# A change to a kernel

A Trainium2 kernel in raw Bass. Each change is traced through the code before it is run; then its result is given, and at the end why.

## The inputs

The reference program's inputs, by name, type and shape:

~~~text
x: float32 [2, 1024, 256]
ctx_1024: float32 [2, 154, 256]
mask_1x1xSxS2_bk1: bool [1, 1, 1024, 154]
L0_xattn_Wq: float32 [256, 1024]
L0_xattn_bq: float32 [1024]
L0_xattn_Wk: float32 [256, 1024]
L0_xattn_bk: float32 [1024]
L0_xattn_Wv: float32 [256, 1024]
L0_xattn_bv: float32 [1024]
L0_xattn_Wo: float32 [1024, 256]
L0_xattn_bo: float32 [256]
L0_ffn_norm_g: float32 [256]
L0_ffn_norm_b: float32 [256]
L0_ffn_slot_g: float32 [256]
L0_ffn_slot_b: float32 [256]
L0_ffn_scale: float32 [1]
L0_ffn_slot_embeds: float32 [16, 64, 256]
L0_ffn_Wg: float32 [16, 256, 512]
L0_ffn_bg: float32 [16, 512]
L0_ffn_Wu: float32 [16, 256, 512]
L0_ffn_bu: float32 [16, 512]
L0_ffn_Wd: float32 [16, 512, 256]
L0_ffn_bd: float32 [16, 256]
~~~

## The kernel

This version passes the check below. Parts that the changes do not touch are left out, as marked.

~~~python
from contextlib import ExitStack
import concourse.bass as bass
from concourse import mybir
P = 128
F32 = mybir.dt.float32
F32R = mybir.dt.float32r
BF16 = mybir.dt.bfloat16
U8 = mybir.dt.uint8
ALU = mybir.AluOpType
ACT = mybir.ActivationFunctionType
AX = mybir.AxisListType.X
EPS = 1e-5
MASKED = -1e30
FAR = 3e38
NS, NT, NA = 3, 2, 3
WK, WV, WQ, WO = range(4)
LOW_DVE = ((WK, 0), (WK, 1), (WQ, 0))
PROLOGUE = [
    ("cT", 0), ("zeros", 0), ("warm", 4), ("zeros", 1), ("split", WK, 0), ("LN", 0), ("cT", 1), ("bk",),
    ("split", WQ, 0), ("K", 0), ("XN", 0), ("warm", 4), ("K", 1), ("xT", 0, 0), ("xT", 0, 1), ("mask",),
    ("split", WK, 1), ("Q", 0, 0), ("K", 2), ("zeros", 3), ("split", WV, 0),
]
EARLY = {
    ("Q", 1, 0): [("K", 4)],
    ("R", 0, 1): [("split", WQ, 1), ("K", 6), ("cT4",), ("V", 0, 0, 0), ("K", 7), ("V", 0, 0, 1), ("split", WV, 1)],
    ("LN", 1): [("VH", 0, 0), ("VL", 0, 0)],
    ("Q", 2, 1): [("VH", 0, 1), ("V", 1, 0, 0), ("VL", 0, 1)],
    ("S", 1, 1, 1): [("V", 1, 0, 1)],
    ("R", 1, 1): [("VH", 1, 0), ("VL", 1, 0), ("V", 1, 1, 0), ("V", 1, 1, 1), ("V", 0, 1, 0)],
    ("S", 2, 0, 1): [("VH", 1, 1), ("VL", 1, 1)],
    ("S", 3, 1, 0): [("split", WO, 0)],
    ("S", 0, 0, 1): [("zeros", 2), ("K", 5)],
    ("S", 4, 0, 0): [("split", WO, 1)],
    ("Q", 2, 0): [("V", 0, 1, 1)],
    ("XN", 1): [("XB", 0)],
    ("Q", 1, 1): [("K", 3)],
    ("S", 0, 0, 0): [("Q", 0, 1)],
}
STEP = "R1 S00 S01 PV0 T0 LN R0 PV1 Q0 XN S10 Q1 T2 S11 T1 xT0 Y0 xT1 Y1"
LATER_DVE = {
    "R": 3.5, "T": 0.5, "SB": 2, "SA": 2, "PV": 1, "XN": -1, ("K", 2): -1, ("Q", 0, 0): -2, ("VL", 0, 0): 3,
    ("K", 5): 1, ("VH", 0, 0): 3, ("K", 1): -3, ("K", 4): -1, "xT1": -1, ("VL", 1, 1): -3, "S10": -2,
    ("split", WO, 1): -1,
}
LATER_ACT = {
    "S": 3.5, "Q": 0.5, "seT": -1, "T": 0.5, "PV0": -1, ("K", 1): -3, "S10": 4.5, "S01": 4.5, "T1": -0.5,
    ("V", 0, 0, 0): -1, "Y0": -3, ("cT", 0): 2, ("XB", 0): 1, "LN": -1, ("Q", 0, 1): 2, "xT0": -1,
    ("XN", 0): -2, ("VL", 0, 0): -2, "T0": -1.5, "xT1": -2,
}
LATER_POOL = {
    "R1": 1, "SA": -0.5, "S10": -1, "T1": 5, "Q0": 1, "SB": -2, ("zeros", 0): -3, "PV1": 3, "Q1": 1, "XN": -3,
    "xT1": -0.5, "T0": 2, "Y1": -2,
}
N2_AT = 19
A_LATE = 2
SLOTS_HEAD = [('H', 0), ('MX', 1, 0), ('H', 1), ('D', 0), ('MX', 1, 1), ('MB', 1, 0)]
LATER_SLOTS_ACT = {('E', 0): 4, ('E', 1): 4, ('E', 2): 7}
LATER_SLOTS_DVE = {'L': 1, 'A': 4}
LATER_SLOTS_POOL = {'E': 1.5}
LATER_EXPERTS_ACT = {'C': 2}
LATER_EXPERTS_DVE = {'HT': -2, 'GU': -1}
STORE_LAG = 3
PASSES = ((0, 0), (1, 0), (0, 1))
LEFT_LAST = ((0, 0), (0, 1), (1, 0))
# ... lines 65 to 69 left out
        now, nxt, last, before = n < steps, n + 1 < steps, 1 <= n <= steps, n >= 2
# ... lines 71 to 84 left out
def part(ev):
    return {"S": lambda: f"S{ev[2]}{ev[3]}", "T": lambda: f"T{ev[2]}", "Q": lambda: f"Q{ev[2]}",
            "PV": lambda: f"PV{ev[2]}", "R": lambda: f"R{ev[2]}", "Y": lambda: f"Y{ev[2]}",
            "xT": lambda: f"xT{ev[2]}"}.get(ev[0], lambda: ev[0])()
def later(order, by):
    at = [i + by.get(ev, by.get(part(ev), by.get(ev[0], 0))) for i, ev in enumerate(order)]
    return [order[i] for i in sorted(range(len(order)), key=lambda i: (at[i], i))]
def in_order(order, *numbers):
    for no in numbers:
        kept = [no[ev] for ev in order if ev in no]
        assert kept == sorted(kept), "an engine's events leave the order of the counts that it raises"
def program(nc, io):
    x, ctx, mask = io["x"], io["ctx_1024"], io["mask_1x1xSxS2_bk1"]
    Wq, bq, Wk, bk = (io["L0_xattn_" + n] for n in ("Wq", "bq", "Wk", "bk"))
# ... lines 99 to 103 left out
    B, N, D = x.shape
    SK = ctx.shape[1]
    DM = Wq.shape[1]
    DH = 64
    E, SLOTS, _ = slot_embeds.shape
    F = Wg.shape[2]
    KD = D // P
    TILES = B * N // P
    TB = N // P
    GROUPS = TILES // 2
    PAIRS = DM // P
    QUADS = PAIRS // 2
    TAIL = SK - P
    PK = 2 * SK
    T4 = 4 * TAIL
    ES = E * SLOTS
    ST = ES // P
    FT = F // P
    DN = D + 2
# ... lines 123 to 125 left out
    for ev in attention_schedule(GROUPS, QUADS):
# ... lines 127 to 130 left out
        at = (t + 1) * len(tail) // ST
# ... lines 132 to 134 left out
    for k, ev in enumerate(norms):
# ... lines 136 to 143 left out
    LAST_K, LAST_V = [[ev for ev in first if ev[0] == kind][-1] for kind in ("K", "V")]
# ... lines 145 to 172 left out
    acc_no, t_no, s_no, high_no, v_no, tail_no = {}, {}, {}, {}, {}, {}
    for ev in prologue + attention + logits + slots + experts + combine:
        if ev[0] in ("cT", "K", "V", "xT", "Q", "PV", "Y", "seT", "x2T", "MX", "MB", "D", "sT", "HT", "EO", "CO"):
# ... lines 176 to 182 left out
        if ev[0] in ("cT", "K", "xT", "Q", "PV", "seT", "x2T", "sT", "HT"):
# ... lines 184 to 192 left out
    def sb(stack, name, shape, dt=F32):
        return stack.enter_context(nc.sbuf_tensor(name, shape, dt))
    def halves(stack, name, shape):
        return [sb(stack, name + "_high", shape, F32R), sb(stack, name + "_low", shape, F32R)]
    def weight_halves(stack, name, shape):
        high = sb(stack, name + "_high", shape, F32R)
        at = -(-nc.sbuf_base // 32) * 32
        low = sb(stack, name + "_low", shape, F32R)
        return [high, low, nc.alloc_sbuf_tensor_at(name + "_raw", shape, F32, offset=at)]
    def sem(name):
        return top.enter_context(nc.semaphore(name))
# ... lines 204 to 207 left out
    gain = sb(top, "gain", [P, D])
    shift = sb(top, "shift", [P, D])
    eps = sb(top, "eps", [P, 2])
    mhalf = sb(top, "mhalf", [P, ST])
    mv2 = sb(top, "mv2", [P, TILES, 2])
    rstd2 = sb(top, "rstd2", [P, TILES])
    neg_amax = sb(top, "neg_amax", [P, TILES])
    csum = sb(top, "csum", [P, TILES])
    crec = sb(top, "crec", [P, TILES])
    wkq = weight_halves(top, "wkq", [P, KD, DM])
    room = -(-nc.sbuf_base // 32) * 32
    att = ExitStack()
    kbd = sb(att, "kbd", [P, B, 2, PAIRS, PK], F32R)
    def small(name, half, at, shape, dt=F32):
        return nc.alloc_sbuf_tensor_at(name, shape, dt, offset=room + 4 * (half * PAIRS * PK + at))
    bo_b = sb(att, "bo_b", [P, D])
    bq_c = sb(att, "bq_c", [P, PAIRS])
    bk_c = sb(att, "bk_c", [P, PAIRS])
    bv_c = sb(att, "bv_c", [P, PAIRS])
    maskb = sb(att, "maskb", [P, TB, SK], BF16)
    wvo = weight_halves(att, "wvo", [P, 2 * DM])
    wv = [w[:, :].rearrange("p (k n) -> p k n", k=KD) for w in wvo]
    wo = [w[:, :].rearrange("p (k n) -> p k n", k=PAIRS) for w in wvo]
    vm = halves(att, "vm", [P, B, PAIRS, 3 * DH])
    vt = halves(att, "vt", [T4, B, QUADS, 4 * DH])
    xn = sb(att, "xn", [P, 2, D])
    bst = sb(att, "bst", [P, 2, 6])
    bmv = sb(att, "bmv", [P, 2, 2])
# ... lines 236 to 238 left out
    nmin = sb(att, "nmin", [P, 2, 2, 2, 2])
# ... lines 240 to 242 left out
    qT = halves(att, "qT", [P, 2, 2, 2 * P])
    expo = sb(att, "expo", [P, 2, 2, 2, 2, SK])
# ... lines 245 to 251 left out
    cT = halves(pro, "cT", [P, KD, B, SK])
    cT4 = halves(pro, "cT4", [P, KD, B, 4, TAIL])
    v_f = sb(pro, "v_f", [T4, 2, 4 * DH])
    quad_mask = sb(pro, "quad_mask", [T4, 4, DH])
# ... lines 256 to 277 left out
    at = (ST + 1) * D
# ... lines 279 to 290 left out
    RAW = 6
    w_raw = sb(ex, "w_raw", [P, RAW, 1024])
    BW = 2 * F + D
# ... lines 294 to 310 left out
    ps = top.enter_context(nc.psum_tensor("ps", [P, 8, 512], F32))
    def acc(no):
        return ps[:, NS + NT + no % NA, :]
    def exp_of(n):
        return ps[:, 2 * (n % 2):2 * (n % 2) + 2, :].rearrange("p c (t n) -> p (c t) n", n=P)
    d_ctx, d_bk, d_x, d_x_rest, d_small, d_bo, d_mask, d_gain, d_se = (sem(s) for s in (
        "d_ctx", "d_bk", "d_x", "d_x_rest", "d_small", "d_bo", "d_mask", "d_gain", "d_se"))
    d_w = [[sem(f"d_w{w}_first"), sem(f"d_w{w}_second")] for w in ("k", "v", "q", "o")]
    d_raw = [sem(f"d_raw{i}") for i in range(RAW)]
    d_bias = sem("d_bias")
    d_lst = sem("d_lst")
    d_lld = [sem(f"d_lld{i}") for i in range(3)]
    d_out = [sem(f"d_out{i}") for i in range(2)]
    const_pool, const_dve, mask_ready = sem("const_pool"), sem("const_dve"), sem("mask_ready")
    zeros_ready, bk_ready = sem("zeros_ready"), sem("bk_ready")
    acc_full, acc_high, acc_free = sem("acc_full"), sem("acc_high"), sem("acc_free")
    split_high = [sem(f"w{w}_high") for w in ("k", "v", "q", "o")]
    split_low = [sem(f"w{w}_low") for w in ("k", "v", "q", "o")]
    v_high, vt_high, v_low, vm_zeros = sem("v_high"), sem("vt_high"), sem("v_low"), sem("vm_zeros")
    cT4_ready = sem("cT4_ready")
    var_ready, rstd_ready, xn_ready, xbo_ready = sem("var_ready"), sem("rstd_ready"), sem("xn_ready"), sem("xbo_ready")
    s_full, s_min, s_exp = sem("s_full"), sem("s_min"), sem("s_exp")
    recip_ready, norm_ready = sem("recip_ready"), sem("norm_ready")
    t_full, t_high, t_free = sem("t_full"), sem("t_high"), sem("t_free")
    mv2_ready, rstd2_ready = sem("mv2_ready"), sem("rstd2_ready")
    dve_step, pool_step = sem("dve_step"), sem("pool_step")
    se_stats, se_var, se_rstd, se_ready = sem("se_stats"), sem("se_var"), sem("se_rstd"), sem("se_ready")
    x2_centered, x2_ready, x2_high, x2_low = sem("x2_centered"), sem("x2_ready"), sem("x2_high"), sem("x2_low")
    l_full, l_ready, amax_ready, colmax_ready = sem("l_full"), sem("l_ready"), sem("amax_ready"), sem("colmax_ready")
# ... lines 340 to 346 left out
    ATT_END = acc_no[("Y", GROUPS - 1, 1)] + 1
    SLOTS_END = acc_no[("sT", B * ST - 1)] + 1
    def wait_used(eng, ev):
        eng.wait_ge(acc_free, acc_no[ev] + 1)
    def wait_high(eng, ev):
        eng.wait_ge(acc_high, high_no[ev] + 1)
    def wait_done(eng, ev):
        eng.wait_ge(acc_full, acc_no[ev] + 1)
    def low_made(e, w):
        if w == 0:
            return (first_low, e + 1) if e < 2 else (gate_low, e - 1)
        return (up_low if w == 1 else down_low), e + 1
    def weight_piece(e, w):
        return [(w_gu[s][:, e % 2, w] if w < 2 else w_d[s][:, e % 2]) for s in range(2)]
    def weight_half(i, c):
        parts = [wk, wvo, wkq, wvo][i]
        if parts is wvo:
            parts = [w[:, :].rearrange("p (k n) -> p k n", k=KD) for w in parts]
        return [w[:, :, c * 512:(c + 1) * 512] for w in parts]
    def key_blocks(p, src):
        keys = src[:, 0:B * SK].rearrange("p (b s) -> p b s", b=B)
        return [(slice(0, DH), slice(0, SK), keys[0:DH]), (slice(DH, P), slice(SK, PK), keys[DH:P])]
    def keys_over(eng):
        wait_done(eng, LAST_K)
        eng.wait_ge(mask_ready, 1)
    def values_over(eng):
        wait_done(eng, LAST_V)
        eng.wait_ge(v_low, 2 * B)
    block = top.enter_context(nc.Block())
    @block.sync
    def _(sp):
        sp.dma_start(ctx_main[:], ctx[:, 0:P].rearrange("b p d -> p b d")).then_inc(d_ctx, 16)
        sp.dma_start(ctx_tail[:], ctx[:, P:SK].rearrange("b p d -> p b d")).then_inc(d_ctx, 16)
        weights = [w.rearrange("(k p) n -> p k n", p=P) for w in (Wk, Wv, Wq)]
        def load_half(i, c):
            sp.dma_start(weight_half(i, c)[2], weights[i][:, :, c * 512:(c + 1) * 512]).then_inc(d_w[i][c], 16)
        load_half(WK, 0)
        sp.dma_start(bk_c[:], bk.rearrange("(m p) -> p m", p=P)).then_inc(d_bk, 16)
        x_t = x.rearrange("b (t p) d -> p (b t) d", p=P)
        sp.dma_start(x1[:, 0:2], x_t[:, 0:2]).then_inc(d_x, 16)
# ... lines 387 to 399 left out
        sp.dma_start(wo[2], Wo.rearrange("(k p) n -> p k n", p=P)).then_inc(d_w[WO][0], 16)
        sp.wait_ge(s_full, s_no[("S", GROUPS // B * QUADS - 1, 1, 1)] + 1)
        sp.dma_start(se[:], slot_embeds.rearrange("(t e) s d -> (e s) t d", e=P // SLOTS)).then_inc(d_se, 16)
        sp.dma_start(sg_b[:], slot_g.unsqueeze(0).to_broadcast([P, D])).then_inc(d_se, 16)
# ... lines 404 to 413 left out
        for bias, at in ((bg, 0), (bu, F), (bd, 2 * F)):
            sp.dma_start(b_raw[:, at:at + bias.shape[1]], bias).then_inc(d_bias, 16)
        for i, (e, w) in enumerate(pieces):
            if i >= RAW:
# ... lines 418 to 423 left out
        out_t = out.rearrange("b (t p) d -> p (b t) d", p=P)
        sp.wait_ge(acc_free, SLOTS_END)
        for i in range(TILES + STORE_LAG):
            if i < TILES:
# ... lines 428 to 437 left out
    def _(pool):
        steps = [0]
        def link(ins):
            steps[0] += 1
            ins.then_inc(pool_step, 1)
            pool.wait_ge(pool_step, steps[0])
        link(pool.memset(ident[:], 0.0))
        link(pool.affine_select(out=ident[:], in_=ident[:], compare_op=ALU.not_equal, fill=1.0, base=0,
                                pattern=[[-1, P]], channel_multiplier=1))
        pool.tensor_copy(ident16[:], ident[:]).then_inc(const_pool, 1)
        def step(ev):
            if ev[0] == "zeros":
                pairs = slice(2 * ev[1], 2 * ev[1] + 2)
                link(pool.memset(kbd[0:DH, :, :, pairs, SK:PK].rearrange("p b s q k -> p (b s) q k").bitcast(F32), 0.0))
                link(pool.memset(kbd[DH:P, :, :, pairs, 0:SK].rearrange("p b s q k -> p (b s) q k").bitcast(F32), 0.0))
                pool.engine_nop().then_inc(zeros_ready, 1)
                if ev[1] == 1:
                    link(pool.memset(quad_mask[:], 1.0))
                    link(pool.affine_select(out=quad_mask[:], in_=quad_mask[:], compare_op=ALU.is_ge, fill=0.0, base=0,
                                            pattern=[[-TAIL, 4], [0, DH]], channel_multiplier=1))
                    pool.affine_select(out=quad_mask[:], in_=quad_mask[:], compare_op=ALU.is_ge, fill=0.0,
                                       base=TAIL - 1, pattern=[[TAIL, 4], [0, DH]], channel_multiplier=-1)\
                        .then_inc(const_pool, 1)
            elif ev[0] == "split" and ev[1:] not in LOW_DVE:
                _, i, c = ev
                high, low, raw = weight_half(i, c)
                pool.wait_ge(split_high[i], c + 1)
                pool.tensor_tensor(low, raw, high, ALU.subtract).then_inc(split_low[i], 1)
            elif ev[0] == "LN":
                g = ev[1]
                if g == 0:
                    pool.wait_ge(const_dve, 1)
                pool.wait_ge(var_ready, g + 1)
                link(pool.tensor_tensor(rstd[:, 0], bmv[:, :, 1], eps[:], ALU.add))
                pool.tensor_tensor(rstd[:, 1], rstd[:, 0], mhalf[:, 0:2], ALU.pow).then_inc(rstd_ready, 1)
            elif ev[0] == "XB" or (ev[0] == "XN" and ev[1]):
# ... lines 474 to 477 left out
                pool.tensor_tensor(x1[:, 2 * g:2 * g + 2], x1[:, 2 * g:2 * g + 2],
                                   bo_b[:].unsqueeze(1).to_broadcast([P, 2, D]), ALU.add).then_inc(xbo_ready, 1)
            elif ev[0] == "R":
                _, n, pp = ev
# ... lines 482 to 506 left out
            elif ev[0] == "N2":
# ... lines 508 to 511 left out
                link(pool.tensor_tensor(x2f[:, i % 3], x2f[:, i % 3], gain[:], ALU.mult))
                pool.tensor_tensor(x2f[:, i % 3], x2f[:, i % 3], shift[:], ALU.add).then_inc(x2_ready, 1)
            elif ev[0] == "x2T":
                i = ev[1]
                pool.wait_ge(x2_high, i + 1)
                pool.tensor_tensor(x2[1][:, i, 0:D], x2f[:, i % 3], x2[0][:, i, 0:D], ALU.subtract).then_inc(x2_low, 1)
            elif ev[0] == "E":
                n = ev[1]
# ... lines 520 to 529 left out
        for ev in order_pool + later(logits + slots, LATER_SLOTS_POOL):
            step(ev)
        wait_used(pool, ("D", B * ST - 1))
        for e, w in pieces:
# ... lines 534 to 538 left out
            pool.tensor_tensor(low, w_raw[:, i % RAW].rearrange("p (k n) -> p k n", k=KD if w == 0 else FT), high,
                               ALU.subtract).then_inc(gate_low if w == 0 else down_low, 1)
    @block.scalar
    def _(act):
        def high_half(ev, dst, src, bias=0.0):
            wait_done(act, ev)
            act.activation(dst, src, ACT.Identity, bias=bias).then_inc(acc_high, 1)
        def split_weights(i, c):
            if i != WO or c == 0:
                act.wait_ge(d_w[i][c], 16)
            if i == WO:
                wait_done(act, LAST_V)
            high, _, raw = weight_half(i, c)
            act.activation(high, raw, ACT.Identity, scale=DH ** -0.5 if i == WK else 1.0).then_inc(split_high[i], 1)
        def weights_high(e, w):
            i = piece_no[e, w]
            act.wait_ge(d_raw[i % RAW], 16 * (i // RAW + 1))
            if e >= 2:
                act.wait_ge(gu_full, e - 1) if w < 2 else wait_done(act, ("EO", e - 2))
            act.copy(weight_piece(e, w)[0],
                     w_raw[:, i % RAW].rearrange("p (k n) -> p k n", k=KD if w < 2 else FT)).then_inc(w_high, 1)
        def step(ev):
            no = acc_no.get(ev)
            if ev[0] == "cT":
                high_half(ev, cT[0][:, ev[1]], acc(no)[:, 0:B * SK].rearrange("p (b s) -> p b s", b=B))
            elif ev[0] == "split":
                split_weights(ev[1], ev[2])
            elif ev[0] == "K":
                p = ev[1]
                if p == 0:
                    act.wait_ge(bk_ready, 1)
                wait_done(act, ev)
                for at, cols, src in key_blocks(p, acc(no)):
                    ins = act.activation(kbd[at, :, 0, p, cols], src, ACT.Identity, bias=bk_c[at, p:p + 1])
                ins.then_inc(acc_high, 1)
            elif ev[0] == "V":
                _, b, c, t = ev
                if t == 0:
                    wait_done(act, ev)
                    act.copy(vm[0][:, b, 4 * c:4 * c + 4, :].rearrange("p q (a d) -> p q a d", a=3)[:, :, 0:3:2],
                             acc(no).rearrange("p (q a d) -> p q a d", q=4, a=2)).then_inc(v_high, 1)
            elif ev[0] == "VH":
                _, b, c = ev
                wait_used(act, ("V", b, c, 1))
                act.copy(vt[0][:, b, 2 * c:2 * c + 2, :], v_f[:]).then_inc(vt_high, 1)
            elif ev[0] == "xT":
                high_half(ev, xT[0][:, ev[2]], acc(no)[:, 0:2 * P])
            elif ev[0] == "Q":
                _, n, pp = ev
                p = 2 * (n % QUADS) + pp
                if n == 0:
                    act.wait_ge(d_small, 32)
                high_half(ev, qT[0][:, n % 2, pp], acc(no)[:, 0:2 * P], bq_c[:, p:p + 1])
            elif ev[0] == "S":
                _, n, pp, j = ev
                s = s_no[ev]
                act.wait_ge(s_min, s + 1)
                for h in range(2):
                    row = expo[:, n % 2, pp, j, h, :]
                    ins = act.activation(row, row, ACT.Exp, scale=-1.0, bias=nmin[:, n % 2, pp, j, h:h + 1],
                                         accum_out=psums[:, n % 2, pp, j, h:h + 1])
                ins.then_inc(s_exp, 1)
            elif ev[0] == "T":
                _, n, t = ev
                k = t_no[ev]
                act.wait_ge(t_full, k + 1)
                if n == 0:
                    keys_over(act)
                if n >= 2:
                    wait_done(act, ("PV", n - 2, 1))
                rows, tiles = (P, 2) if t < 2 else (T4, 1)
                act.copy(pT[0][0:rows, n % 2, 2 * t:2 * t + tiles],
                         ps[0:rows, NS + k % NT, 0:tiles * 2 * P].rearrange("p (t n) -> p t n", t=tiles))\
# ... lines 612 to 621 left out
            elif ev[0] == "x2T":
                i = ev[1]
                high_half(ev, x2T[0][:, i % 2], acc(no)[:, 0:2 * P].rearrange("p (k s) -> p k s", k=KD))
                if i == 0:
                    act.wait_ge(acc_free, ATT_END)
                act.copy(x2[0][:, i, 0:D], x2f[:, i % 3]).then_inc(x2_high, 1)
            elif ev[0] == "L":
# ... lines 629 to 650 left out
            elif ev[0] == "sT":
                b, t = divmod(ev[1], ST)
                wait_done(act, ev)
                for k in range(KD):
                    ins = act.copy(sT[0][:, k, 2 * t:2 * t + 2, b, :],
                                   acc(no)[:, k * P:(k + 1) * P].rearrange("p (e s) -> p e s", e=2))
                ins.then_inc(acc_high, 1)
            elif ev[0] == "GU":
                e = ev[1]
                act.wait_ge(gu_full, e + 1)
                if e >= 1:
                    act.wait_ge(hid_ready, e)
                act.activation(gate[:], ps[:, 2 * (e % 2), :], ACT.Gelu).then_inc(gate_ready, 1)
                if e + 2 < E:
                    weights_high(e + 2, 0)
# ... lines 666 to 671 left out
            elif ev[0] == "C":
                i = ev[1]
                act.wait_ge(d_lld[i % 3], 16 * (i // 3 + 1))
                act.activation(lraw[:, i % 3], lraw[:, i % 3], ACT.Exp, bias=neg_amax[:, i:i + 1],
                               accum_out=csum[:, i:i + 1]).then_inc(c_ready, 1)
            elif ev[0] == "CT":
                _, i, c = ev
# ... lines 679 to 688 left out
        for ev in order_act + later(logits + slots, LATER_SLOTS_ACT):
# ... lines 690 to 699 left out
        for ev in later(experts, LATER_EXPERTS_ACT) + combine:
            step(ev)
    @block.vector
    def _(dve):
        steps = [0]
        def link(ins):
            steps[0] += 1
            ins.then_inc(dve_step, 1)
            dve.wait_ge(dve_step, steps[0])
        def low_half(ev, dst, src, high, bias=None):
            dve.wait_ge(acc_high, high_no[ev] + 1)
            if bias is None:
                dve.tensor_tensor(dst, src, high, ALU.subtract).then_inc(acc_free, 1)
            else:
                dve.scalar_tensor_tensor(out=dst, in0=src, scalar=bias, in1=high, op0=ALU.add, op1=ALU.subtract)\
                    .then_inc(acc_free, 1)
        dve.memset(eps[:], EPS)
        dve.memset(mhalf[:], -0.5)
        dve.memset(ones[:], 1.0).then_inc(const_dve, 1)
        def weights_low(e):
            for w in ((0, 1) if e < 2 else (1,)):
                i = piece_no[e, w]
                high, low = weight_piece(e, w)
                dve.wait_ge(w_high, i + 1)
                dve.tensor_tensor(low, w_raw[:, i % RAW].rearrange("p (k n) -> p k n", k=KD), high, ALU.subtract)\
                    .then_inc(up_low if w else first_low, 1)
# ... lines 726 to 728 left out
        def step(ev):
# ... lines 730 to 733 left out
            elif ev[0] == "cT4":
                wait_used(dve, ("cT", KD - 1))
                for s in range(2):
                    for kk in range(KD):
# ... lines 738 to 740 left out
            elif ev[0] == "split" and ev[1:] in LOW_DVE:
# ... lines 742 to 744 left out
                if i == WK:
                    dve.scalar_tensor_tensor(out=low, in0=raw, scalar=DH ** -0.5, in1=high, op0=ALU.mult,
                                             op1=ALU.subtract).then_inc(split_low[i], 1)
                else:
                    dve.tensor_tensor(low, raw, high, ALU.subtract).then_inc(split_low[i], 1)
            elif ev[0] == "bk":
                dve.wait_ge(d_bk, 16)
                dve.tensor_scalar(bk_c[:], bk_c[:], DH ** -0.5, None, ALU.mult).then_inc(bk_ready, 1)
            elif ev[0] == "mask":
                dve.wait_ge(d_mask, 16)
                dve.tensor_scalar(maskb[:], mask_u8[:], MASKED, None, ALU.mult).then_inc(mask_ready, 1)
            elif ev[0] == "K":
                p = ev[1]
                if p == 0:
                    dve.wait_ge(bk_ready, 1)
                dve.wait_ge(acc_high, high_no[ev] + 1)
                for at, cols, src in key_blocks(p, acc(no)):
                    ins = dve.scalar_tensor_tensor(out=kbd[at, :, 1, p, cols], in0=src, scalar=bk_c[at, p:p + 1],
                                                   in1=kbd[at, :, 0, p, cols], op0=ALU.add, op1=ALU.subtract)
                ins.then_inc(acc_free, 1)
            elif ev[0] == "V":
                _, b, c, t = ev
                if t == 0:
                    src = acc(no).rearrange("p (q a d) -> p q a d", q=4, a=2)
                    view = [v[:, b, 4 * c:4 * c + 4, :].rearrange("p q (a d) -> p q a d", a=3)[:, :, 0:3:2] for v in vm]
                    dve.wait_ge(v_high, v_no[ev] + 1)
                    dve.tensor_tensor(view[1], src, view[0], ALU.subtract).then_inc(acc_free, 1)
                else:
                    wait_done(dve, ev)
                    if tail_no[ev]:
                        dve.wait_ge(v_low, tail_no[ev])
                    else:
                        dve.wait_ge(const_pool, 2)
                    dve.tensor_tensor(v_f[:], acc(no)[0:T4, :].rearrange("p (q n) -> p q n", q=2),
                                      quad_mask[:].rearrange("p a d -> p (a d)").unsqueeze(1).to_broadcast([T4, 2, 4 * DH]),
                                      ALU.mult).then_inc(acc_free, 1)
            elif ev[0] == "VL":
                _, b, c = ev
# ... lines 783 to 785 left out
                dve.tensor_tensor(vt[1][:, b, 2 * c:2 * c + 2, :], v_f[:], vt[0][:, b, 2 * c:2 * c + 2, :],
                                  ALU.subtract).then_inc(v_low, 1)
            elif ev[0] == "LN":
                g = ev[1]
# ... lines 790 to 808 left out
            elif ev[0] == "Q":
                _, n, pp = ev
                p = 2 * (n % QUADS) + pp
                if n == 0:
                    dve.wait_ge(d_small, 32)
                low_half(ev, qT[1][:, n % 2, pp], acc(no)[:, 0:2 * P], qT[0][:, n % 2, pp], bq_c[:, p:p + 1])
            elif ev[0] == "S":
                _, n, pp, j = ev
                s = s_no[ev]
                dve.wait_ge(s_full, s + 1)
                if s == 0:
                    dve.wait_ge(mask_ready, 1)
                if n >= 2:
                    dve.wait_ge(norm_ready, 2 * (n - 2) + pp + 1)
                for h in range(2):
                    ins = dve.tensor_tensor_reduce(
                        out=expo[:, n % 2, pp, j, h, :], in0=ps[:, s % NS, h * SK:(h + 1) * SK],
                        in1=maskb[:, (2 * (n // QUADS) + j) % TB], scale=-1.0, scalar=FAR, op0=ALU.add, op1=ALU.min,
                        accum_out=nmin[:, n % 2, pp, j, h:h + 1])
                ins.then_inc(s_min, 1)
            elif ev[0] == "R":
                _, n, pp = ev
                dve.wait_ge(s_exp, s_no[("S", n, pp, 1)] + 1)
                if n >= 2:
                    dve.wait_ge(norm_ready, 2 * (n - 2) + pp + 1)
                dve.reciprocal(prec[:, n % 2, pp], psums[:, n % 2, pp]).then_inc(recip_ready, 1)
            elif ev[0] == "T":
                _, n, t = ev
                k = t_no[ev]
                dve.wait_ge(t_high, k + 1)
                if n == 0:
                    keys_over(dve)
                rows, tiles = (P, 2) if t < 2 else (T4, 1)
                dve.tensor_tensor(pT[1][0:rows, n % 2, 2 * t:2 * t + tiles],
                                  ps[0:rows, NS + k % NT, 0:tiles * 2 * P].rearrange("p (t n) -> p t n", t=tiles),
                                  pT[0][0:rows, n % 2, 2 * t:2 * t + tiles], ALU.subtract).then_inc(t_free, 1)
            elif ev[0] == "PV":
                _, n, pp = ev
# ... lines 847 to 850 left out
            elif ev[0] == "Y":
# ... lines 852 to 854 left out
                dve.wait_ge(xbo_ready, g + 1)
                dve.tensor_tensor(x1[:, i], acc(no)[:, 0:D], x1[:, i], ALU.add).then_inc(acc_free, 1)
                wait_used(dve, ev)
                link(dve.bn_stats(bst2[:], x1[:, i]))
# ... lines 859 to 873 left out
            elif ev[0] == "SB":
# ... lines 875 to 879 left out
                dve.scalar_tensor_tensor(out=se[:, t], in0=se[:, t], scalar=srs[:, 1, t:t + 1], in1=sb_b[:],
                                         op0=ALU.mult, op1=ALU.add).then_inc(se_ready, 1)
            elif ev[0] == "seT":
                t = ev[1]
# ... lines 884 to 886 left out
            elif ev[0] == "N2":
# ... lines 888 to 893 left out
                dve.tensor_scalar(x2f[:, i % 3], x1[:, i], mv2[:, i, 0:1], rstd2[:, i:i + 1],
                                  ALU.subtract, ALU.mult).then_inc(x2_centered, 1)
            elif ev[0] == "x2T":
                i = ev[1]
                if i == 1:
                    dve.wait_ge(acc_free, ATT_END)
                    dve.memset(x2[0][:, :, D:D + 1].bitcast(F32), 1.0)
                    dve.memset(x2[0][:, :, D + 1:DN].bitcast(F32), 0.0)
# ... lines 902 to 914 left out
            elif ev[0] == "MX":
# ... lines 916 to 920 left out
                dve.tensor_reduce(part_nb, acc(no).rearrange("p (t n) -> p t n", t=4), AX, ALU.max, negate=True)\
                    .then_inc(acc_free, 1)
                wait_used(dve, ev)
                dve.tensor_tensor(diag[:], ident[:].unsqueeze(1).to_broadcast([P, 4, P]),
                                  part_nb.unsqueeze(2).to_broadcast([P, 4, P]), ALU.mult).then_inc(diag_ready, 1)
            elif ev[0] == "MB":
                _, b, c = ev
                wait_done(dve, ev)
                dve.tensor_copy(nb_b[:, b, c * 512:(c + 1) * 512], acc(no)).then_inc(acc_free, 1)
            elif ev[0] == "H":
                n = ev[1]
                dve.wait_ge(d_high, n + 1)
                if n == 0:
                    dve.wait_ge(l_full, TILES)
                dve.tensor_tensor(disp[1][n % 3], exp_of(n), disp[0][n % 3], ALU.subtract).then_inc(d_low, 1)
            elif ev[0] == "D":
                n = ev[1]
# ... lines 938 to 941 left out
                dve.tensor_scalar(slot_f[:, n % 2], acc(no)[:, 0:D], den[:, n % 2:n % 2 + 1], None, ALU.mult)\
                    .then_inc(acc_free, 1)
            elif ev[0] == "sT":
                b, t = divmod(ev[1], ST)
                dve.wait_ge(acc_high, high_no[ev] + 1)
                for k in range(KD):
                    at = (slice(None), k, slice(2 * t, 2 * t + 2), b)
                    ins = dve.tensor_tensor(sT[1][at], acc(no)[:, k * P:(k + 1) * P].rearrange("p (e s) -> p e s", e=2),
                                            sT[0][at], ALU.subtract)
                ins.then_inc(acc_free, 1)
            elif ev[0] == "GU":
                e = ev[1]
# ... lines 954 to 964 left out
            elif ev[0] == "EO":
# ... lines 966 to 971 left out
                for b, at in enumerate(places):
                    ins = dve.tensor_tensor(eo[1][at], acc(no)[64 * b:64 * b + 64, 0:D], eo[0][at], ALU.subtract)
                ins.then_inc(acc_free, 1)
            elif ev[0] == "C":
                i = ev[1]
# ... lines 977 to 979 left out
            elif ev[0] == "CT":
# ... lines 981 to 984 left out
                dve.tensor_tensor(combT[1][at].rearrange("p t n -> p (t n)"), ps[:, k % 4, :],
                                  combT[0][at].rearrange("p t n -> p (t n)"), ALU.subtract).then_inc(ct_low, 1)
            elif ev[0] == "CO":
                i = ev[1]
# ... lines 989 to 993 left out
                dve.scalar_tensor_tensor(out=outb[:, i % 2], in0=acc(no)[:, 0:D], scalar=crec[:, i:i + 1],
                                         in1=x1[:, i], op0=ALU.mult, op1=ALU.add).then_inc(out_ready, 1)
                dve.wait_ge(out_ready, i + 1)
                dve.engine_nop().then_inc(acc_free, 1)
        for ev in order_dve + later(logits + slots, LATER_SLOTS_DVE):
            step(ev)
# ... lines 1000 to 1006 left out
        dve.wait_ge(b_high, 1)
        dve.tensor_tensor(b_row[32:32 + E], b_raw[:], b_row[0:E], ALU.subtract).then_inc(b_low, 1)
        weights_low(1)
        for ev in later(experts, LATER_EXPERTS_DVE) + combine:
            step(ev)
    @block.tensor
    def _(pe):
        def bank(ev):
            no = acc_no[ev]
            if no >= NA:
                pe.wait_ge(acc_free, no - NA + 1)
            return acc(no)
        pe.wait_ge(const_pool, 1)
        def step(ev):
            if ev[0] == "warm":
# ... lines 1022 to 1034 left out
            elif ev[0] == "K":
                p = ev[1]
                dst = bank(ev)
                if p == 0:
                    wait_used(pe, ("cT", KD - 1))
                pe.wait_ge(split_low[WK], 1 + p // 4)
                for n, (s, m) in enumerate(PASSES):
                    for k in range(KD):
# ... lines 1043 to 1046 left out
            elif ev[0] == "V":
                _, b, c, t = ev
                dst = bank(ev)
                pe.wait_ge(split_high[WV], 1 + c)
                if t == 1:
                    pe.wait_ge(cT4_ready, 1)
                rows = P if t == 0 else T4
                for n, (s, m) in enumerate(PASSES):
                    if m == 1:
                        pe.wait_ge(split_low[WV], 1 + c)
                    for k in range(KD):
                        lhs = cT[s][:, k, b, 0:P] if t == 0 else cT4[s][:, k, b].rearrange("p a t -> p (a t)")
# ... lines 1059 to 1068 left out
            elif ev[0] == "Q":
# ... lines 1070 to 1076 left out
                for r, (s, m) in enumerate(PASSES):
                    if m == 1:
                        wait_used(pe, ("xT", g, 1))
                    for k in range(KD):
                        ins = pe.matmul(dst[:, 0:2 * P], wkq[s][:, k, p * P:(p + 1) * P], xT[m][:, k],
                                        start=(r == 0 and k == 0), stop=(r == 2 and k == KD - 1))
                ins.then_inc(acc_full, 1)
            elif ev[0] == "S":
                _, n, pp, j = ev
                g, q = divmod(n, QUADS)
                s_i, tile = s_no[ev], 2 * g + j
                b, p = tile // TB, 2 * q + pp
                if n < QUADS and j == 0:
                    wait_used(pe, ("K", p))
                    pe.wait_ge(zeros_ready, n + 1)
                if s_i >= NS:
                    pe.wait_ge(s_min, s_i - NS + 1)
                wait_high(pe, ("Q", n, pp))
                dst = ps[:, s_i % NS, 0:PK]
                for r, (s, m) in enumerate(LEFT_LAST):
                    if s == 1:
                        wait_used(pe, ("Q", n, pp))
                    ins = pe.matmul(dst, qT[s][:, n % 2, pp, j * P:(j + 1) * P], kbd[:, b, m, p, :],
                                    start=(r == 0), stop=(r == 2))
                ins.then_inc(s_full, 1)
            elif ev[0] == "T":
                _, n, t = ev
                k = t_no[ev]
                if k >= NT:
                    pe.wait_ge(t_free, k - NT + 1)
                pe.wait_ge(norm_ready, 2 * n + 1 + (t > 0))
                for j in range(2):
                    if t < 2:
                        for h in range(2):
                            ins = pe.transpose(ps[:, NS + k % NT, (2 * h + j) * P:(2 * h + j + 1) * P],
                                               prob[:, n % 2, j, 2 * t + h, 0:P], ident[:])
                    else:
# ... lines 1114 to 1136 left out
            elif ev[0] == "Y":
                _, g, j = ev
                dst = bank(ev)
                for p in range(PAIRS):
                    if p >= PAIRS - 2:
                        wait_high(pe, ("PV", QUADS * g + QUADS - 1, p - PAIRS + 2))
                    if g == 0 and p == 0:
                        pe.wait_ge(split_low[WO], 2)
                    for r, (s, m) in enumerate(LEFT_LAST):
                        if s == 1 and p >= PAIRS - 2:
                            wait_used(pe, ("PV", QUADS * g + QUADS - 1, p - PAIRS + 2))
                        ins = pe.matmul(dst[:, 0:D], oT[s][:, p, j * P:(j + 1) * P], wo[m][:, p],
                                        start=(p == 0 and r == 0), stop=(p == PAIRS - 1 and r == 2))
# ... lines 1150 to 1158 left out
                i = ev[1]
                dst = bank(ev)
                pe.wait_ge(x2_ready, i + 1)
                for k in range(KD):
                    ins = pe.transpose(dst[:, k * P:(k + 1) * P], x2f[:, i % 3, k * P:(k + 1) * P], ident[:])
                ins.then_inc(acc_full, 1)
            elif ev[0] == "L":
                i = ev[1]
                wait_used(pe, ("x2T", i))
                if i >= 2:
                    pe.wait_ge(l_ready, i - 1)
                elif i == 0:
                    pe.wait_ge(s_min, len(s_no))
                    pe.wait_ge(t_free, len(t_no))
                    wait_used(pe, ("seT", ST - 1))
                for c in range(2):
                    for r, (s, m) in enumerate(PASSES):
                        for k in range(KD):
                            ins = pe.matmul(ps[:, 2 * (i % 2) + c, :], x2T[s][:, i % 2, k],
                                            seT[m][:, k, c * 512:(c + 1) * 512],
                                            start=(r == 0 and k == 0), stop=(r == 2 and k == KD - 1))
                ins.then_inc(l_full, 1)
            elif ev[0] == "MX":
                _, b, c = ev
                dst = bank(ev)
# ... lines 1184 to 1214 left out
            elif ev[0] == "GU":
# ... lines 1216 to 1218 left out
                if e == 0:
                    pe.wait_ge(acc_free, SLOTS_END)
                    pe.wait_ge(d_low, B * ST)
                    pe.wait_ge(l_ready, TILES)
# ... lines 1223 to 1277 left out
        for ev in prologue + attention + logits + slots + experts + combine:
            step(ev)
    top.close()
_INS = ['x', 'ctx_1024', 'mask_1x1xSxS2_bk1', 'L0_xattn_Wq', 'L0_xattn_bq', 'L0_xattn_Wk', 'L0_xattn_bk',
# ... lines 1282 to 1284 left out
def kernel(**inputs):
# ... lines 1286 to 1291 left out
    for name in _INS:
        a = _np.ascontiguousarray(inputs[name])
        arrays[f"in_{name}_dram"] = a
        io[name] = nc.dram_tensor(f"in_{name}_dram", a.shape, _mybir.dt.from_np(a.dtype), kind="ExternalInput").ap()
    shape = inputs["x"].shape
    slots = inputs["L0_ffn_slot_embeds"].shape
    io["out"] = nc.dram_tensor("out_0_dram", shape, _mybir.dt.float32, kind="ExternalOutput").ap()
    io["logits"] = nc.dram_tensor("logits_dram", (shape[0] * shape[1], slots[0] * slots[1]),
# ... lines 1300 to 1304 left out
~~~

## The check

Each version is built for the chip and then run in the instruction-level simulator with its race detector on. The run must end, and the outputs must be finite and agree with the reference within bounds. A version can fail by a data race, a semaphore race, a deadlock, NaN or inf, wrong values, a read of memory that it has not written, or a refusal by the build. The simulator fills memory that was never written with NaN and refuses most reads of bytes that still belong to an earlier tile.

## Change 1, to the kernel above

~~~diff
--- before.py
+++ after.py
@@ -16,9 +16,9 @@
 WK, WV, WQ, WO = range(4)
 LOW_DVE = ((WK, 0), (WK, 1), (WQ, 0))
 PROLOGUE = [
-    ("cT", 0), ("zeros", 0), ("warm", 4), ("zeros", 1), ("split", WK, 0), ("LN", 0), ("cT", 1), ("bk",),
+    ("cT", 0), ("warm", 4), ("zeros",), ("split", WK, 0), ("LN", 0), ("cT", 1), ("bk",),
     ("split", WQ, 0), ("K", 0), ("XN", 0), ("warm", 4), ("K", 1), ("xT", 0, 0), ("xT", 0, 1), ("mask",),
-    ("split", WK, 1), ("Q", 0, 0), ("K", 2), ("zeros", 3), ("split", WV, 0),
+    ("split", WK, 1), ("Q", 0, 0), ("K", 2), ("split", WV, 0),
 ]
 EARLY = {
     ("Q", 1, 0): [("K", 4)],
@@ -29,7 +29,7 @@
     ("R", 1, 1): [("VH", 1, 0), ("VL", 1, 0), ("V", 1, 1, 0), ("V", 1, 1, 1), ("V", 0, 1, 0)],
     ("S", 2, 0, 1): [("VH", 1, 1), ("VL", 1, 1)],
     ("S", 3, 1, 0): [("split", WO, 0)],
-    ("S", 0, 0, 1): [("zeros", 2), ("K", 5)],
+    ("S", 0, 0, 1): [("K", 5)],
     ("S", 4, 0, 0): [("split", WO, 1)],
     ("Q", 2, 0): [("V", 0, 1, 1)],
     ("XN", 1): [("XB", 0)],
@@ -48,7 +48,7 @@
     ("XN", 0): -2, ("VL", 0, 0): -2, "T0": -1.5, "xT1": -2,
 }
 LATER_POOL = {
-    "R1": 1, "SA": -0.5, "S10": -1, "T1": 5, "Q0": 1, "SB": -2, ("zeros", 0): -3, "PV1": 3, "Q1": 1, "XN": -3,
+    "R1": 1, "SA": -0.5, "S10": -1, "T1": 5, "Q0": 1, "SB": -2, "PV1": 3, "Q1": 1, "XN": -3,
     "xT1": -0.5, "T0": 2, "Y1": -2,
 }
 N2_AT = 19
@@ -217,7 +217,7 @@
     wkq = weight_halves(top, "wkq", [P, KD, DM])
     room = -(-nc.sbuf_base // 32) * 32
     att = ExitStack()
-    kbd = sb(att, "kbd", [P, B, 2, PAIRS, PK], F32R)
+    kbd = sb(att, "kbd", [P, B, 4, PAIRS, SK], F32R)
     def small(name, half, at, shape, dt=F32):
         return nc.alloc_sbuf_tensor_at(name, shape, dt, offset=room + 4 * (half * PAIRS * PK + at))
     bo_b = sb(att, "bo_b", [P, D])
@@ -322,7 +322,7 @@
     d_lld = [sem(f"d_lld{i}") for i in range(3)]
     d_out = [sem(f"d_out{i}") for i in range(2)]
     const_pool, const_dve, mask_ready = sem("const_pool"), sem("const_dve"), sem("mask_ready")
-    zeros_ready, bk_ready = sem("zeros_ready"), sem("bk_ready")
+    bk_ready = sem("bk_ready")
     acc_full, acc_high, acc_free = sem("acc_full"), sem("acc_high"), sem("acc_free")
     split_high = [sem(f"w{w}_high") for w in ("k", "v", "q", "o")]
     split_low = [sem(f"w{w}_low") for w in ("k", "v", "q", "o")]
@@ -363,9 +363,8 @@
         if parts is wvo:
             parts = [w[:, :].rearrange("p (k n) -> p k n", k=KD) for w in parts]
         return [w[:, :, c * 512:(c + 1) * 512] for w in parts]
-    def key_blocks(p, src):
-        keys = src[:, 0:B * SK].rearrange("p (b s) -> p b s", b=B)
-        return [(slice(0, DH), slice(0, SK), keys[0:DH]), (slice(DH, P), slice(SK, PK), keys[DH:P])]
+    def keys_of(src):
+        return src[:, 0:B * SK].rearrange("p (b s) -> p b s", b=B)
     def keys_over(eng):
         wait_done(eng, LAST_K)
         eng.wait_ge(mask_ready, 1)
@@ -447,17 +446,12 @@
         pool.tensor_copy(ident16[:], ident[:]).then_inc(const_pool, 1)
         def step(ev):
             if ev[0] == "zeros":
-                pairs = slice(2 * ev[1], 2 * ev[1] + 2)
-                link(pool.memset(kbd[0:DH, :, :, pairs, SK:PK].rearrange("p b s q k -> p (b s) q k").bitcast(F32), 0.0))
-                link(pool.memset(kbd[DH:P, :, :, pairs, 0:SK].rearrange("p b s q k -> p (b s) q k").bitcast(F32), 0.0))
-                pool.engine_nop().then_inc(zeros_ready, 1)
-                if ev[1] == 1:
-                    link(pool.memset(quad_mask[:], 1.0))
-                    link(pool.affine_select(out=quad_mask[:], in_=quad_mask[:], compare_op=ALU.is_ge, fill=0.0, base=0,
-                                            pattern=[[-TAIL, 4], [0, DH]], channel_multiplier=1))
-                    pool.affine_select(out=quad_mask[:], in_=quad_mask[:], compare_op=ALU.is_ge, fill=0.0,
-                                       base=TAIL - 1, pattern=[[TAIL, 4], [0, DH]], channel_multiplier=-1)\
-                        .then_inc(const_pool, 1)
+                link(pool.memset(quad_mask[:], 1.0))
+                link(pool.affine_select(out=quad_mask[:], in_=quad_mask[:], compare_op=ALU.is_ge, fill=0.0, base=0,
+                                        pattern=[[-TAIL, 4], [0, DH]], channel_multiplier=1))
+                pool.affine_select(out=quad_mask[:], in_=quad_mask[:], compare_op=ALU.is_ge, fill=0.0,
+                                   base=TAIL - 1, pattern=[[TAIL, 4], [0, DH]], channel_multiplier=-1)\
+                    .then_inc(const_pool, 1)
             elif ev[0] == "split" and ev[1:] not in LOW_DVE:
                 _, i, c = ev
                 high, low, raw = weight_half(i, c)
@@ -568,9 +562,8 @@
                 if p == 0:
                     act.wait_ge(bk_ready, 1)
                 wait_done(act, ev)
-                for at, cols, src in key_blocks(p, acc(no)):
-                    ins = act.activation(kbd[at, :, 0, p, cols], src, ACT.Identity, bias=bk_c[at, p:p + 1])
-                ins.then_inc(acc_high, 1)
+                act.activation(kbd[:, :, 0, p, :], keys_of(acc(no)), ACT.Identity, bias=bk_c[:, p:p + 1])\
+                    .then_inc(acc_high, 1)
             elif ev[0] == "V":
                 _, b, c, t = ev
                 if t == 0:
@@ -592,8 +585,8 @@
             elif ev[0] == "S":
                 _, n, pp, j = ev
                 s = s_no[ev]
-                act.wait_ge(s_min, s + 1)
                 for h in range(2):
+                    act.wait_ge(s_min, 2 * s + h + 1)
                     row = expo[:, n % 2, pp, j, h, :]
                     ins = act.activation(row, row, ACT.Exp, scale=-1.0, bias=nmin[:, n % 2, pp, j, h:h + 1],
                                          accum_out=psums[:, n % 2, pp, j, h:h + 1])
@@ -758,10 +751,8 @@
                 if p == 0:
                     dve.wait_ge(bk_ready, 1)
                 dve.wait_ge(acc_high, high_no[ev] + 1)
-                for at, cols, src in key_blocks(p, acc(no)):
-                    ins = dve.scalar_tensor_tensor(out=kbd[at, :, 1, p, cols], in0=src, scalar=bk_c[at, p:p + 1],
-                                                   in1=kbd[at, :, 0, p, cols], op0=ALU.add, op1=ALU.subtract)
-                ins.then_inc(acc_free, 1)
+                dve.scalar_tensor_tensor(out=kbd[:, :, 1, p, :], in0=keys_of(acc(no)), scalar=bk_c[:, p:p + 1],
+                                         in1=kbd[:, :, 0, p, :], op0=ALU.add, op1=ALU.subtract).then_inc(acc_free, 1)
             elif ev[0] == "V":
                 _, b, c, t = ev
                 if t == 0:
@@ -821,11 +812,10 @@
                 if n >= 2:
                     dve.wait_ge(norm_ready, 2 * (n - 2) + pp + 1)
                 for h in range(2):
-                    ins = dve.tensor_tensor_reduce(
-                        out=expo[:, n % 2, pp, j, h, :], in0=ps[:, s % NS, h * SK:(h + 1) * SK],
+                    dve.tensor_tensor_reduce(
+                        out=expo[:, n % 2, pp, j, h, :], in0=ps[:, (2 * s + h) % NS, 0:SK],
                         in1=maskb[:, (2 * (n // QUADS) + j) % TB], scale=-1.0, scalar=FAR, op0=ALU.add, op1=ALU.min,
-                        accum_out=nmin[:, n % 2, pp, j, h:h + 1])
-                ins.then_inc(s_min, 1)
+                        accum_out=nmin[:, n % 2, pp, j, h:h + 1]).then_inc(s_min, 1)
             elif ev[0] == "R":
                 _, n, pp = ev
                 dve.wait_ge(s_exp, s_no[("S", n, pp, 1)] + 1)
@@ -1088,16 +1078,16 @@
                 b, p = tile // TB, 2 * q + pp
                 if n < QUADS and j == 0:
                     wait_used(pe, ("K", p))
-                    pe.wait_ge(zeros_ready, n + 1)
-                if s_i >= NS:
-                    pe.wait_ge(s_min, s_i - NS + 1)
+                if 2 * s_i + 1 >= NS:
+                    pe.wait_ge(s_min, 2 * s_i + 2 - NS)
                 wait_high(pe, ("Q", n, pp))
-                dst = ps[:, s_i % NS, 0:PK]
                 for r, (s, m) in enumerate(LEFT_LAST):
                     if s == 1:
                         wait_used(pe, ("Q", n, pp))
-                    ins = pe.matmul(dst, qT[s][:, n % 2, pp, j * P:(j + 1) * P], kbd[:, b, m, p, :],
-                                    start=(r == 0), stop=(r == 2))
+                    for h in range(2):
+                        rows = slice(h * DH, (h + 1) * DH)
+                        ins = pe.matmul(ps[:, (2 * s_i + h) % NS, 0:SK], qT[s][rows, n % 2, pp, j * P:(j + 1) * P],
+                                        kbd[rows, b, m, p, :], start=(r == 0), stop=(r == 2))
                 ins.then_inc(s_full, 1)
             elif ev[0] == "T":
                 _, n, t = ev
@@ -1168,7 +1158,7 @@
                 if i >= 2:
                     pe.wait_ge(l_ready, i - 1)
                 elif i == 0:
-                    pe.wait_ge(s_min, len(s_no))
+                    pe.wait_ge(s_min, 2 * len(s_no))
                     pe.wait_ge(t_free, len(t_no))
                     wait_used(pe, ("seT", ST - 1))
                 for c in range(2):
~~~

### Trace

1. Hunks in order.
 - PROLOGUE, EARLY, LATER_POOL: `("zeros", 0..3)` become one `("zeros",)`, so list positions shift.
 - `kbd`: [P, B, 2, PAIRS, PK] becomes [P, B, 4, PAIRS, SK].
 - `zeros_ready` is removed; `key_blocks` becomes `keys_of`.
 - Pool `zeros` keeps only `quad_mask`.
 - ACT and DVE `K`: one full-partition instruction each.
 - ACT `S` waits per head; DVE `S` reads bank `(2 * s + h) % NS` and increments `s_min` per head.
 - PE `S`: six matmuls of 64 rows into two banks, with a new `s_min` wait.
 - PE `L`: `2 * len(s_no)`.

2. Is `kbd` larger, and do its overlays move? PK = 2*SK, so 2*PAIRS*PK = 4*PAIRS*SK: the same bytes per b and in total. `small` places tensors at `half*PAIRS*PK` words from `room`. Halves 0 and 1 together are still exactly the b = 0 part, now indices 0,1 and 2,3. The `se` load waits `s_full` for `("S", GROUPS // B * QUADS - 1, 1, 1)`, the last score of batch 0, and `s_full` still rises once per S. The other `small` calls are left out; nothing printed moves a boundary they use.

3. Was the zero block needed? Before, both heads of a pair shared one 128-row contraction, so the off-diagonal blocks had to be zero. Now head h contracts only `rows = slice(h * DH, (h + 1) * DH)` of both `qT` and `kbd`. Rows 0–63 hold the first head's keys and rows 64–127 the second's, as in the old blocks. Sums equal the old ones minus zero products. Indices 2 and 3 are never written, but `m` is only 0 or 1 in LEFT_LAST, so PE never reads them. The unwritten-memory suspicion closes on `kbd[rows, b, m, p, :]`.

4. Writers of `kbd`. ACT writes `kbd[:, :, 0, p, :]`, shape [P, B, SK], from `keys_of` of the same shape with a [P, 1] bias. DVE writes index 1 with one PSUM input (`in0`) and one SBUF input, which the Trainium skill allows, after `acc_high`. Its increment of `acc_free` is what PE awaits with `wait_used(pe, ("K", p))` at j = 0 of the first group. Each K covers both batches, so later groups need no fresh wait. Count per event stays one on both semaphores.

5. Operands of the new matmuls. lhsT is [64, 128] and rhs [64, SK], both starting at partition 0 or 64, which are legal row-tile starts by the Trainium skill's tensor engine page. Output is [128, SK] in one bank. B*SK already fits a bank in K, so SK does. The Trainium skill does not say that float32r needs an even column count.

6. Do two row tiles meet in one bank? The PSUM page warns that different row tiles must not write one bank at once. In score s, h = 0 goes to (2s)%3 and h = 1 to (2s+1)%3, always different. Bank reuse after three heads flips parity, so the other row tile arrives there later; that needs ordering, tested next. Each bank gets its own `start=(r == 0)`, and first_mm clears only its own bank.

7. PE against DVE. Head number c = 2s+h reuses the bank of c-3.
 - s = 0: banks 0, 1; no wait, `1 >= 3` is false.
 - s = 1: banks 2, 0; waits `s_min >= 1`, so DVE has finished c = 0 in bank 0. DVE may still read bank 1, untouched.
 - s = 2: banks 1, 2; waits 3, so c = 0, 1, 2 are done. c = 3 in bank 0 is untouched.
 - s = 10: banks 2, 0 (c = 20, 21); waits 19, so c up to 18 is done; c = 17 and 18 were the previous users.
 - Last S: the same formula, 2s-1.
 The wait also orders the earlier row tile's writes, because DVE read that bank after `s_full`. The last matmul, h = 1 and r = 2, carries `s_full`; matmuls complete in program order per the tensor engine page, so h = 0 is covered.

8. ACT. `s_min` is 2s+1 after head 0 of score s and 2s+2 after head 1; ACT waits `2 * s + h + 1`, exactly those. DVE writing row h = 1 and `nmin` at h = 1 while ACT works on h = 0 touches different bytes. Reuse two groups later is still held by `norm_ready`. `L` waits for twice the number of scores before using banks 0–3, correct. Any `s_min` wait in left-out lines cannot be checked.

9. Who waited on the removed block? PE's `zeros_ready` wait goes with its producer. `quad_mask` still makes the second `const_pool` increment, for `dve.wait_ge(const_pool, 2)`. Its first and middle steps remain linked. `("zeros",)` has one element; `part` and the step branches test `ev[0]` first, as for `("bk",)`.

10. Do shifted positions break a count order? Uniform shifts change nothing; only events straddling a removed entry can. Near `zeros 2`, ACT moves `("Q", 0, 1)` by +2. If early events precede their key, the list is Q01 at a, S000 at a+1, K5 at a+2: Q01 lands at a+2, tied with K5, and `(at[i], i)` keeps Q01 first. If they follow the key, the tie resolves the same way. DVE's K5 at +1 ties with its successor and stays first. In the prologue, K1 at -3 ties with K0 and stays behind it. `in_order` would reject other breakage; `attention_schedule` is left out.

11. Does the shallower ring (PE previously three scores ahead) deadlock? PE S(s) needs only head 0 of S(s-1) on DVE. Risk lies in DVE `R`, which waits for ACT `s_exp`, while ACT runs S late.
 - R0 at x+4+3.5 comes after DVE's S10 (x+8-2). ACT's S01 at x+4.5 is preceded by PV0 and T0, which PE issues before S10.
 - R1 lands after S00 and S01 on DVE; ACT's S11 needs only T1, issued on PE before the next S00.
 - ACT's S10, where no early events stand between it and T1, follows T1, hence PE's S11, which needs DVE S10, already ahead of R0.
 - VL(1,1) at -3 precedes S(2,0,0) on DVE and needs ACT's VH(1,1); no ACT event from PE's S(2,0,1) or later precedes that.
 No cycle appears in the printed STEP order.

12. Weighing. No fault was found. The riskiest access is the second head's matmul into a bank the other row tile and DVE used; `pe.wait_ge(s_min, 2 * s_i + 2 - NS)` closes it. What remains is unseen: other `s_min` waits and the exact schedule. The forecast is that the check should be met.

Verdict before the run: it passes the check (chance of passing: 82 in 100).

### Result

The version passed the check. It also gave the right result on a Trainium2 chip.

## Why change 1 passed

A near version failed with a data race:

~~~text
PsumBankConflict: PSUM bank conflict (core 0): PE WRITE(ps) and the earlier PE WRITE(ps) both use PSUM bank 0, partitions 0-31, and nothing orders them: the earlier instruction is PE instruction #51 and engine PE is only synchronized with PE instructions through #38. PSUM collision: two Tensor Engine matmuls from different row tiles (stationary operands at SBUF partitions 0 and 64, tiling mode 64x128) write the same PSUM bank quadrant (partitions 0-127 and 0-127) without ordering. The PE array runs different row tiles of one tiling mode concurrently; on trn2 this is NRT error 1004 (PSUM_COLLISION) at 4 or more fp32 columns per matmul and silently wrong sums at 1-2 columns.
[cut]
~~~

From that version to this one (the hunks that bear on the fault; 9 others are left out):

~~~diff
--- before.py
+++ after.py
@@ -593,6 +586,6 @@
                 _, n, pp, j = ev
                 s = s_no[ev]
-                act.wait_ge(s_min, s + 1)
                 for h in range(2):
+                    act.wait_ge(s_min, 2 * s + h + 1)
                     row = expo[:, n % 2, pp, j, h, :]
                     ins = act.activation(row, row, ACT.Exp, scale=-1.0, bias=nmin[:, n % 2, pp, j, h:h + 1],
@@ -822,9 +813,8 @@
                     dve.wait_ge(norm_ready, 2 * (n - 2) + pp + 1)
                 for h in range(2):
-                    ins = dve.tensor_tensor_reduce(
-                        out=expo[:, n % 2, pp, j, h, :], in0=ps[:, s % NS, h * SK:(h + 1) * SK],
+                    dve.tensor_tensor_reduce(
+                        out=expo[:, n % 2, pp, j, h, :], in0=ps[:, (2 * s + h) % NS, 0:SK],
                         in1=maskb[:, (2 * (n // QUADS) + j) % TB], scale=-1.0, scalar=FAR, op0=ALU.add, op1=ALU.min,
-                        accum_out=nmin[:, n % 2, pp, j, h:h + 1])
-                ins.then_inc(s_min, 1)
+                        accum_out=nmin[:, n % 2, pp, j, h:h + 1]).then_inc(s_min, 1)
             elif ev[0] == "R":
                 _, n, pp = ev
@@ -1089,16 +1079,14 @@
                 if n < QUADS and j == 0:
                     wait_used(pe, ("K", p))
-                    pe.wait_ge(zeros_ready, n + 1)
-                if s_i >= NS:
-                    pe.wait_ge(s_min, s_i - NS + 1)
+                if 2 * s_i + 1 >= NS:
+                    pe.wait_ge(s_min, 2 * s_i + 2 - NS)
                 wait_high(pe, ("Q", n, pp))
-                dst = ps[:, s_i % NS, 0:PK]
                 for r, (s, m) in enumerate(LEFT_LAST):
                     if s == 1:
                         wait_used(pe, ("Q", n, pp))
                     for h in range(2):
-                        at = slice(h * DH, (h + 1) * DH)
-                        ins = pe.matmul(dst[:, h * SK:(h + 1) * SK], qT[s][at, n % 2, pp, j * P:(j + 1) * P], kbd[at, b, m, p, h * SK:(h + 1) * SK],
-                                    start=(r == 0 and h == 0), stop=(r == 2))
+                        rows = slice(h * DH, (h + 1) * DH)
+                        ins = pe.matmul(ps[:, (2 * s_i + h) % NS, 0:SK], qT[s][rows, n % 2, pp, j * P:(j + 1) * P],
+                                        kbd[rows, b, m, p, :], start=(r == 0), stop=(r == 2))
                 ins.then_inc(s_full, 1)
             elif ev[0] == "T":
@@ -1171,5 +1159,5 @@
                     pe.wait_ge(l_ready, i - 1)
                 elif i == 0:
-                    pe.wait_ge(s_min, len(s_no))
+                    pe.wait_ge(s_min, 2 * len(s_no))
                     pe.wait_ge(t_free, len(t_no))
                     wait_used(pe, ("seT", ST - 1))
~~~

Splitting the 128-row score contraction into two 64-row matmuls creates two row tiles. By the Trainium skill's PSUM page, and by the message, different row tiles of one tiling mode must not write one PSUM bank quadrant unordered. That rule decides the case.

The near version sent both heads to `dst[:, h * SK:(h + 1) * SK]` in one bank. Its run reported row tiles at SBUF partitions 0 and 64 writing bank 0, with nothing ordering them; the pair in the message fits these heads. Disjoint columns did not help. In the kernel before the change one 128-row contraction served both heads, so no second row tile existed.

Here `ps[:, (2 * s_i + h) % NS, 0:SK]` gives the heads of a score different banks. A bank returns after three heads, now with the other row tile. `pe.wait_ge(s_min, 2 * s_i + 2 - NS)` covers that: score 1 waits for 1, so head 0's read of bank 0 is done. That read waited on `s_full`, after head 0's matmuls. DVE's per-head increment, ACT's `2 * s + h + 1` and `2 * len(s_no)` keep the counts in step. Dropping the PE wait was not run.

The trace in hindsight. Steps 6 and 7 decided it: separate banks per score, and a wait before a bank changes row tile. Their counts recompute: thresholds 1, 3 and 19 for scores 1, 2 and 10.

Step 11 is false in "ACT's S11 needs only T1". On ACT, `S11` lands at 13+3.5 = 16.5, behind T1 at 13.5, but also behind `xT0` at 14 and `xT1` at 15 where a step holds them. PE issues those before the next `S00` too, so the conclusion stands.

Step 11's "R1 lands after S00 and S01 on DVE" also fails at n = 2 in the printed `STEP` order. The events that `EARLY` attaches to `("R", 1, 1)` and `("S", 2, 0, 1)` push `S(2,0,1)` back, so `R(1,1)` at +3.5 comes before it whether early events precede or follow their key. Step 8's "two groups later" should read two values of `n` later, since a group spans `QUADS` of them; the `norm_ready` wait is for `n - 2`.

Steps 10 and 11 rested partly on the left-out `attention_schedule`; step 5 left float32r's column count open, and step 8 left unseen `s_min` waits. The pass settles these for this run: no order assertion, no deadlock, no refusal. The stated chip run also gave the right result.

To carry over. When one full-height matmul is split into row tiles, check that different row tiles of one tiling mode never write one PSUM bank quadrant unordered, both within a group and when the bank ring returns; disjoint columns are not enough.
